# A change to a kernel

A Trainium2 kernel in raw Bass. Each change is traced through the code before it is run; then its result is given, and at the end why.

## The inputs

From the reference program:

~~~python
kernel_name = 'mk_xattn_ffn_d2_seqx_r8_957b13'
~~~

The reference program's inputs, by name, type and shape:

~~~text
x: float32 [4, 256, 256]
ctx_1024: float32 [4, 256, 128]
fside_BxSx2_0: float32 [4, 256, 2]
L0_xattn_Wq: float32 [256, 256]
L0_xattn_Wkv: float32 [128, 512]
L0_xattn_Wout: float32 [256, 256]
L0_xattn_bout: float32 [256]
L0_ffn_router_weight: float32 [16, 256]
L0_ffn_e_bias: float32 [16]
L0_ffn_w_up: float32 [16, 256, 128]
L0_ffn_w_down: float32 [16, 128, 256]
L0_ffn_shared_up: float32 [256, 512]
L0_ffn_shared_down: float32 [512, 256]
L1_xattn_Wq: float32 [256, 256]
L1_xattn_bq: float32 [256]
L1_xattn_Wk: float32 [128, 256]
L1_xattn_bk: float32 [256]
L1_xattn_Wv: float32 [128, 256]
L1_xattn_bv: float32 [256]
L1_xattn_Wkv_dca: float32 [128, 512]
L1_xattn_bkv_dca: float32 [512]
L1_xattn_qn_w: float32 [16]
L1_xattn_qn_b: float32 [16]
L1_xattn_kn_w: float32 [16]
L1_xattn_kn_b: float32 [16]
L1_xattn_kn_dca_w: float32 [16]
L1_xattn_kn_dca_b: float32 [16]
L1_xattn_Wo: float32 [256, 256]
L1_xattn_bo: float32 [256]
L1_ffn_gate_w: float32 [60, 256]
L1_ffn_shared_gate_w: float32 [1, 256]
L1_ffn_w13: float32 [60, 352, 256]
L1_ffn_w2: float32 [60, 256, 176]
L1_ffn_se_gate_up_w: float32 [1408, 256]
L1_ffn_se_down_w: float32 [256, 704]
~~~

## The kernel

This version passes the check below. Parts that the changes do not touch are left out, as marked.

~~~python
from contextlib import ExitStack
import numpy as np
import concourse.bass as bass
from concourse import mybir
from concourse.alu_op_type import AluOpType as ALU
ACT = mybir.ActivationFunctionType
F32 = mybir.dt.float32
BF16 = mybir.dt.bfloat16
U32 = mybir.dt.uint32
AX_X = mybir.AxisListType.X
P = 128
D = 256
KD = D // P
B = 4
S = 256
# ... lines 16 to 51 left out
class Chain:
    def __init__(self, eng, sem, base=0):
        self.eng, self.sem, self.base, self.n = eng, sem, base, 0
    def link(self, ins):
        self.n += 1
        ins.then_inc(self.sem, 1)
        self.eng.wait_ge(self.sem, self.base + self.n)
# ... lines 59 to 64 left out
    def sem(self, name, ctx=None):
        s = (ctx or self.ctx).enter_context(self.nc.semaphore(name))
        if ctx is not None:
            self.stage_sems.append(s)
        return s
# ... lines 70 to 123 left out
def transposed_copy(nc, m, i, bank, dst):
    return nc.scalar.copy(dst[:, :, i * P:(i + 1) * P],
# ... lines 126 to 157 left out
def prep_l0(nc, m, io, block, ctx):
    lay = L0
    def sem(n):
        return m.sem("p0_" + n, ctx)
# ... lines 162 to 169 left out
    step, xn_ready, xt_ps, xt_ready = sem("step"), sem("xn_ready"), sem("xt_ps"), sem("xt_ready")
# ... lines 171 to 176 left out
    ps = m.ps
# ... lines 178 to 244 left out
    def _(dve):
        chain = Chain(dve, step)
# ... lines 247 to 283 left out
    def _(act):
# ... lines 285 to 288 left out
        for i in range(NT):
            act.wait_ge(kv_ps, i + 1)
            nc.scalar.copy(m.v0[:, i, :, 0:lay.hd],
# ... lines 292 to 322 left out
def split_scalar(nc, act, m, splits, split_ps, part_dma, hi_ready, rest_ready, mid_ready):
    def high(s):
# ... lines 325 to 327 left out
        nc.scalar.copy(m.part[:, s % SB, 0, :], m.ps[:, SPLIT_BANKS[s % SB], :]).then_inc(hi_ready, 1)
    high(splits[0])
    for s in splits:
# ... lines 331 to 333 left out
        nc.scalar.copy(m.part[:, s % SB, 1, :], m.rest[:, s % SB, :]).then_inc(mid_ready, 1)
# ... lines 335 to 357 left out
def load_side(eng, m, lay, dst, src, loaded, u, b):
    bt, g = u // lay.groups, u % lay.groups
    GT, hd = G // lay.row_tiles, lay.hd
    for k in range(lay.row_tiles):
        row, dims = k * P // 2, (g * G + k * GT) * hd
        stack = m.stacks[lay.name][src][dims:dims + GT * hd, :, bt * S:(bt + 1) * S]
        eng.dma_start(dst[row:row + lay.rows, b, :, :], stack.rearrange("(h d) j t -> (d j) h t", d=hd)
# ... lines 365 to 378 left out
def attention(nc, m, lay, io, block, w_dram, b_dram, v_bias=None, late=None):
# ... lines 380 to 382 left out
    ps = m.ps
# ... lines 384 to 392 left out
    with ExitStack() as ctx:
        def sem(n):
            return m.sem(lay.name + "a_" + n, ctx)
# ... lines 396 to 410 left out
        s_ps, s_max, step, neg_ready = sem("s_ps"), sem("s_max"), sem("step"), sem("neg_ready")
# ... lines 412 to 616 left out
        def _(dve):
            chain = Chain(dve, step)
# ... lines 619 to 692 left out
        def _(act):
            def maxima_rows(u):
# ... lines 695 to 697 left out
                nc.scalar.copy(negT[:, u % 2, :], ps[0:2 * SH * G, 7, 384:512].bitcast(BF16)
# ... lines 699 to 706 left out
            def copied_sums(gi):
# ... lines 708 to 710 left out
                nc.scalar.copy(sumsT[:, gi % 2, :], ps[:, 6, :]).then_inc(sums_copied, 1)
            def token_copy(c):
# ... lines 713 to 715 left out
                nc.scalar.copy(tok[:, c % 2, :, :].rearrange("p q r -> p (q r)"), ps[:, 7, 0:QT * P]
# ... lines 717 to 754 left out
def route_and_experts_l0(nc, m, io):
    with ExitStack() as ctx:
        def sem(n):
            return m.sem("r0_" + n, ctx)
# ... lines 759 to 769 left out
        ld, step, root_in, root_out, xn_ready, xt_ps, xt_ready, logit_ps, score_ready = (sem(n) for n in (
            "ld", "step", "root_in", "root_out", "xn_ready", "xt_ps", "xt_ready", "logit_ps", "score_ready"))
# ... lines 772 to 793 left out
        ps = m.ps
# ... lines 795 to 824 left out
        def _(pe):
# ... lines 826 to 835 left out
            def outputs(n):
                half, e = n // SH0, n % SH0
                pe.wait_ge(hid_done, n + 1)
                for t in range(4):
                    if half and e == 0:
                        pe.wait_ge(y_copied, t + 1)
                    ins = nc.tensor.matmul(ps[:, 2 + t, 0:D], hid[:, n % 2, t * P:(t + 1) * P], sdown[:, e, :],
                                           start=(e == 0), stop=(e == SH0 - 1))
                ins.then_inc(down_ps, 1)
# ... lines 845 to 855 left out
            for n in range(2 * SH0):
                if n + 1 < 2 * SH0:
                    hidden(n + 1)
                outputs(n)
# ... lines 860 to 963 left out
        def _(act):
# ... lines 965 to 971 left out
            def copied_values(i):
                act.wait_ge(v_ps, i + 1)
                for a in range(1 + i % 2):
                    ins = nc.scalar.copy(m.v1[:, i, :, a * (hd + 1):a * (hd + 1) + hd],
                                         ps[:, 7, a * D:(a + 1) * D].rearrange("p (h e) -> p h e", h=H))
                ins.then_inc(v_copied, 1)
            def copy_half(half):
                act.wait_ge(down_ps, SH0 * (half + 1))
                for t in range(4):
                    if half:
                        act.wait_ge(added, t + 1)
                    nc.scalar.copy(ysh[:, t, :], ps[:, 2 + t, 0:D]).then_inc(y_copied, 1)
# ... lines 984 to 1024 left out
            def queries(n):
# ... lines 1026 to 1029 left out
                if n in (21, 22):
                    p = n - 21
                    act.wait_ge(qh_turned, p + 1)
                    for t in (2 * p, 2 * p + 1):
                        ins = nc.scalar.copy(m.xT[:, :, t * P:(t + 1) * P], ps[:, 6 + p, t % 2 * D:(t % 2 + 1) * D
# ... lines 1035 to 1059 left out
        def _(dve):
            chain = Chain(dve, step)
# ... lines 1062 to 1277 left out
class LateQueries:
    def __init__(self, nc, m, ctx):
        def sem(n):
            return m.sem("lq_" + n, ctx)
# ... lines 1282 to 1286 left out
        (self.step, self.root_in, self.root_out, self.xn_ready, self.turned, self.copied, self.q_ps, self.cent) = (
            sem(n) for n in ("step", "root_in", "root_out", "xn_ready", "turned", "copied", "q_ps", "cent"))
# ... lines 1289 to 1318 left out
    def scalar_copied(self, act, p):
        m = self.m
        act.wait_ge(self.turned, p + 1)
        for t in (2 * p, 2 * p + 1):
            i = TILES + t
            ins = self.nc.scalar.copy(m.xT[:, :, i * P:(i + 1) * P], m.ps[:, 6 + p, t % 2 * D:(t % 2 + 1) * D].rearrange(
# ... lines 1325 to 1392 left out
E1, I1, TOP1 = 60, 176, 4
I1S = 704
CH = -(-I1S // P)
LAST = I1S - (CH - 1) * P
HC = I1 // 2
ROUND = 12
OVER = -(-(T * TOP1 // P) // ROUND) * ROUND
BLOCKS = E1 + OVER
FURTHER = OVER // ROUND
EARLY = 12
RING = 24
PAIRS = EARLY // 2
ROWS = TOP1 * T
HALVES = 2
UNITS = HALVES * CH
MASK_UNIT = 0
TABLE_INSIDE, TABLE_BEHIND, TABLE_AFTER = {6: 0, 7: 2, 8: 5}, {7: 3, 8: 6}, {4: 1, 5: 4, 6: 7}
HBUF, YSH = 3, 3
XBUF, YBUF, FETCH = 11, 4, 8
FETCH_UNIT, FETCH_AT = UNITS - 4, (0, 2, 4, 6, FETCH)
def ring_slot(m, b):
    s = b % RING
    return (m.ew13, m.ew2, s) if s < EARLY else (m.ew13b, m.ew2b, s - EARLY)
def ring_loads(b):
    q, counts = b // 2, 0
    for p in range(q % (RING // 2), q + 1, RING // 2):
        counts += 32 if 2 * p < E1 else 64
    return counts
def load_weights(eng, m, io, b):
    w13, w2, s = ring_slot(m, b)
    sem = m.ew_loaded[b % RING // 2]
    for w, dram in ((w13, "L1_w13"), (w2, "L1_w2")):
        eng.dma_start(w[:, s:s + 2, :, :].rearrange("p a c n -> p a (c n)"), io[dram][b:b + 2, :, :].rearrange(
            "a p n -> p a n")).then_inc(sem, 16)
def load_further(sp, m, io, b):
    for a in (b, b + 1):
        w13, w2, s = ring_slot(m, a)
        o = a - E1
        e = sp.value_load(m.over[0:1, 1 + o:2 + o], min_val=0, max_val=E1 - 1)
        for w, dram in ((w13, "L1_w13"), (w2, "L1_w2")):
            sp.dma_start(w[:, s, :, :].rearrange("p c n -> p (c n)"), io[dram][bass.ds(e, 1), :, :].rearrange(
                "a p n -> p (a n)")).then_inc(m.ew_loaded[b % RING // 2], 16)
def further_blocks(nc, link, m, cmp, over_f, incl):
    v, iota, half = nc.vector, m.iota, OVER // 2
    for a in range(2):
        own = slice(a * half, (a + 1) * half)
        link(v.tensor_tensor(cmp, bcast(incl[:], 1, half), bcast(iota[:, own], 2, E1), ALU.is_le))
        link(v.tensor_reduce(over_f[:, 1 + a * half:1 + (a + 1) * half], cmp, AX_X, ALU.add))
    v.tensor_copy(over_f[:, 0:1], incl[:, E1 - 1:E1])
    link(v.tensor_scalar(cmp[:, 0, 0:OVER], over_f[:, 1:1 + OVER], float(E1 - 1), None, ALU.min))
    v.tensor_copy(m.over[:, 0:1], over_f[0:1, 0:1])
    v.tensor_copy(m.over[:, 1:1 + OVER], cmp[0:1, 0, 0:OVER]).then_inc(m.over_ready, 1)
def fetch_rows(nc, m, b):
    nc.gpsimd.indirect_dma_start(m.xg[:, b % XBUF, :], None, m.x_rows, bass.IndirectOffsetOnAxis(m.token[:, b:b + 1], 0)
                                 ).then_inc(m.x_loaded[b % XBUF], 16)
def route_shared_l1(nc, m, io, block, ctx):
    def sem(n):
        return m.sem("r1_" + n, ctx)
    def sb(n, shape, dt=F32, parts=P):
        return m.sb("r1_" + n, [parts] + shape, dt, ctx)
    NC = E1 + 1
    gw, iota = sb("gw", [KD, NC]), m.iota
    logit, prob = sb("logit", [NT, NC]), sb("prob", [NT, E1])
    top, total = sb("top", [NT]), sb("total", [NT])
    topw, idx8, idxf = sb("topw", [NT, 8]), sb("idx8", [NT, 8], U32), sb("idxf", [NT, 8])
    hot = sb("hot", [TOP1, NT, E1])
    mask_bf = sb("mask_bf", [NT, E1], BF16)
    upper, upper_bf, ones_bf = sb("upper", [P]), sb("upper_bf", [P], BF16), sb("ones_bf", [P], BF16)
    count, marks, extra, incl = sb("count", [E1]), sb("marks", [NT]), sb("extra", [E1]), sb("incl", [E1])
    shift, picked = sb("shift", [E1]), sb("picked", [TOP1, NT])
    slot_of = logit[:, :, 0:E1]
    ones_e = sb("ones_e", [E1])
    dest, turn, blk, low, value = (sb(n, [TOP1, NT]) for n in ("dest", "turn", "blk", "low", "value"))
    at_low, at_blk = sb("at_low", [2, TOP1, P]), sb("at_blk", [2, TOP1, 2 * BLOCKS])
    many = at_blk[:, 0, :, :].rearrange("p j n -> p (j n)")[:, 0:E1 * (NT - 1)].rearrange("p (e n) -> p e n", e=E1)
    over_cmp = at_blk[:].rearrange("p a j n -> p (a j n)")[:, 0:OVER // 2 * E1].rearrange("p (o e) -> p o e", e=E1)
    row_f, empty = at_low[:, 0, 0, 0:BLOCKS], sb("empty", [BLOCKS])
    over_f = sb("over_f", [1 + OVER])
    hid, lin = sb("hid", [HBUF, TILES * P]), sb("lin", [2, TILES * P])
    zeros_bf = sb("zeros_bf", [2 * D], BF16, parts=1)
    ysh = m.xg[:, FETCH:FETCH + YSH, :]
    zero_row = ysh[0:BLOCKS // TOP1, 0, :]
    ld, step, root_in, root_out, xn_ready, xt_ps, xt_ready, logit_ps, logit_ready, exp_in, exp_out = (
        sem(n) for n in ("ld", "step", "root_in", "root_out", "xn_ready", "xt_ps", "xt_ready", "logit_ps",
                         "logit_ready", "exp_in", "exp_out"))
    mask_ready, rank_ps, gate_ready, slot_ready, blk_ready, table_ps, row_ready = (sem(n) for n in (
        "mask_ready", "rank_ps", "gate_ready", "slot_ready", "blk_ready", "table_ps", "row_ready"))
    gu_ps, silu_done, hid_done, y_ps, y_copied, added, zero_set, zero_sent = (sem(n) for n in (
        "gu_ps", "silu_done", "hid_done", "y_ps", "y_copied", "added", "zero_set", "zero_sent"))
    sw_loaded = [sem(f"sw_loaded{c}") for c in range(CH)]
# ... lines 1483 to 1488 stand in the diff
    @block.sync
    def _(sp):
        sp.dma_start(gw[:], io["L1_gates_T"].rearrange("(c p) n -> p c n", p=P)).then_inc(ld, 16)
        sp.dma_start(m.iota[:], io["iota"].partition_broadcast(P)).then_inc(ld, 16)
        sp.dma_start(upper[:], io["upper"]).then_inc(ld, 16)
        sp.dma_start(dest[:], io["dest"]).then_inc(ld, 16)
        sp.dma_start(empty[:], io["empty"].partition_broadcast(P)).then_inc(ld, 16)
        for c in range(CH):
            own = slice(2 * c * P, min(2 * (c + 1) * P, 2 * I1S))
            sp.dma_start(sw13[:, :, own], io["L1_shared_w13"].rearrange("(k p) n -> p k n", p=P)[:, :, own]
                         ).then_inc(sw_loaded[c], 16)
            if c == 1:
                sp.dma_start(sw2[:, 0:CH - 1, :], io["L1_shared_w2"][0:(CH - 1) * P, :].rearrange(
                    "(c p) n -> p c n", p=P)).then_inc(sw2_loaded, 16)
                sp.dma_start(sw2[0:LAST, CH - 1, :], io["L1_shared_w2"][(CH - 1) * P:I1S, :]
                             ).then_inc(sw2_loaded, 16)
        sp.wait_ge(zero_set, 1)
        sp.dma_start(m.x_rows[T:T + BLOCKS // TOP1, :], zero_row).then_inc(zero_sent, 16)
        sp.wait_ge(xn_ready, NT)
        sp.dma_start(m.x_rows[0:T, :].rearrange("(i p) d -> p i d", p=P), m.xn[:]).then_inc(m.x_sent, 16)
        for q in range(PAIRS, RING // 2):
            load_weights(sp, m, io, 2 * q)
    @block.tensor
    def _(pe):
        def gate_up(q):
            h, c = q // CH, q % CH
            if h == 0:
                pe.wait_ge(sw_loaded[c], 16)
            if q >= 2:
                pe.wait_ge(silu_done, q - 1)
            for a in range(2 if c < CH - 1 else 1):
                if a == 1 and q in TABLE_INSIDE:
                    table(TABLE_INSIDE[q])
                own = slice((2 * c + a) * P, (2 * c + a + 1) * P)
                for k in range(KD):
                    ins = nc.tensor.matmul(ps[:, 2 * (q % 2) + a, :], sw13[:, k, own],
                                           m.xT[:, k, h * TILES * P:(h + 1) * TILES * P],
                                           start=(k == 0), stop=(k == KD - 1))
            ins.then_inc(gu_ps, 1)
        def outputs(q):
            h, c = q // CH, q % CH
            rows = P if c < CH - 1 else LAST
            pe.wait_ge(hid_done, q + 1)
            if q == 0:
                pe.wait_ge(sw2_loaded, 32)
            for t in range(TILES):
                if c == 0 and h > 0:
                    pe.wait_ge(y_copied, (h - 1) * TILES + t // 2 * 2 + 2)
                if c == 0 and t % 2 == 0:
                    nc.tensor.matmul(ps[:, 4 + t // 2, :], zeros_bf[:, 0:P], zeros_bf[:], start=True, stop=False)
                nc.tensor.matmul(ps[:, 4 + t // 2, (t % 2) * D:(t % 2 + 1) * D],
                                 hid[0:rows, q % HBUF, t * P:(t + 1) * P], sw2[0:rows, c, :],
                                 start=False, stop=(c == CH - 1 and t % 2 == 1)).then_inc(y_ps, 1)
        def ranks():
            pe.wait_ge(mask_ready, 1)
            for i in range(NT):
                for j in range(i + 1):
                    nc.tensor.matmul(ps[:, 7, i * E1:(i + 1) * E1], (upper_bf if j == i else ones_bf)[:],
                                     mask_bf[:, j, :], start=(j == 0), stop=(j == i))
            for j in range(NT):
                ins = nc.tensor.matmul(ps[:, 6, 0:E1], ones_bf[:], mask_bf[:, j, :],
                                       start=(j == 0), stop=(j == NT - 1))
            ins.then_inc(rank_ps, 1)
        def table(i):
            pe.wait_ge(blk_ready, i + 1)
            for j in range(TOP1):
                ins = nc.tensor.matmul(ps[:, 6, 0:2 * BLOCKS], at_low[:, i % 2, j, :], at_blk[:, i % 2, j, :],
                                       start=(i == 0 and j == 0), stop=(i == NT - 1 and j == TOP1 - 1))
            ins.then_inc(table_ps, 1)
        for i in range(NT):
            pe.wait_ge(xn_ready, i + 1)
            if i >= 2:
                pe.wait_ge(xt_ready, i - 1)
            transpose_tile(nc, m, 4 + i % 2, m.xn[:, i, :]).then_inc(xt_ps, 1)
        pe.wait_ge(xt_ready, NT)
        pe.wait_ge(ld, 80)
        for i in range(NT):
            ins = matmul_tile(nc, ps[:, 6, i * NC:(i + 1) * NC], m.xT, i, gw)
        ins.then_inc(logit_ps, 1)
        gate_up(0)
        gate_up(1)
        for q in range(UNITS):
            if q + 2 < UNITS:
                gate_up(q + 2)
            if q + 2 in TABLE_BEHIND:
                table(TABLE_BEHIND[q + 2])
            if q < UNITS - 1:
                outputs(q)
# ... lines 1577 to 1580 left out
        m.last_outputs = lambda: outputs(UNITS - 1)
    @block.scalar
    def _(act):
        def silu(q):
            b, last = 2 * (q % 2), q % CH == CH - 1
            rows, up = (slice(0, LAST), ps[LAST:2 * LAST, b, :]) if last else (slice(0, P), ps[:, b + 1, :])
            act.wait_ge(gu_ps, q + 1)
            if q >= 2:
                act.wait_ge(hid_done, q - 1)
            if q >= HBUF:
                act.wait_ge(y_ps, TILES * (q - HBUF + 1))
            nc.scalar.activation(hid[rows, q % HBUF, :], ps[rows, b, :], ACT.Silu)
            nc.scalar.copy(lin[rows, q % 2, :], up).then_inc(silu_done, 1)
        def shared_tile(i):
            act.wait_ge(y_ps, TILES * (CH * (i // TILES + 1) - 1) + i % TILES // 2 * 2 + 2)
# ... lines 1596 to 1607 left out
        nc.scalar.activation(m.gate[:], logit[:, :, E1], ACT.Sigmoid).then_inc(gate_ready, 1)
        act.wait_ge(exp_in, 1)
        nc.scalar.activation(hot[:, 1, :, :], hot[:, 0, :, :], ACT.Exp).then_inc(exp_out, 1)
        silu(0)
        silu(1)
        for q in range(2, UNITS):
            silu(q)
# ... lines 1615 to 1617 left out
        def last_copies():
            for t in range(TILES):
                shared_tile(NT - TILES + t)
        m.last_copies = last_copies
    @block.gpsimd
    def _(pool):
        def multiply(q):
            rows = slice(0, P if q % CH < CH - 1 else LAST)
            pool.wait_ge(silu_done, q + 1)
            nc.gpsimd.tensor_tensor(hid[rows, q % HBUF, :], hid[rows, q % HBUF, :], lin[rows, q % 2, :], ALU.mult
                                    ).then_inc(hid_done, 1)
        def add_tile(i):
            pool.wait_ge(y_copied, i + 1)
            nc.gpsimd.tensor_tensor(m.xs[:, i, :], m.xs[:, i, :], ysh[:, i % YSH, :], ALU.add).then_inc(added, 1)
        nc.gpsimd.memset(zero_row, 0.0).then_inc(zero_set, 1)
        for q in range(UNITS):
            multiply(q)
            if q % CH == 1 and q > CH:
                for t in range(TILES):
                    add_tile((q // CH - 1) * TILES + t)
            if q == FETCH_UNIT:
                pool.wait_ge(row_ready, 1)
                pool.wait_ge(m.x_sent, 16)
            if q >= FETCH_UNIT:
                for b in range(FETCH_AT[q - FETCH_UNIT], FETCH_AT[q - FETCH_UNIT + 1]):
                    fetch_rows(nc, m, b)
        for t in range(TILES):
            add_tile(NT - TILES + t)
    @block.vector
    def _(dve):
        chain = Chain(dve, step)
        link, v = chain.link, nc.vector
        layernorm_vector(nc, dve, chain, m, 1e-5, root_in, root_out, xn_ready, True)
        dve.wait_ge(ld, 80)
        v.tensor_copy(upper_bf[:], upper[:])
        v.memset(ones_bf[:], 1.0)
        v.memset(zeros_bf[:], 0.0)
        v.memset(ones_e[:], 1.0)
        v.tensor_scalar(marks[:], iota[:, 1:1 + NT], float(P), None, ALU.mult)
        dve.wait_ge(logit_ps, 1)
        v.tensor_copy(logit[:].rearrange("p i e -> p (i e)"), ps[:, 6, 0:NT * NC]).then_inc(logit_ready, 1)
        dve.wait_ge(logit_ready, 1)
        lg = logit[:, :, 0:E1]
        link(v.tensor_reduce(top[:], lg, AX_X, ALU.max))
        v.tensor_tensor(hot[:, 0, :, :], lg, bcast(top[:], 2, E1), ALU.subtract).then_inc(exp_in, 1)
        dve.wait_ge(exp_out, 1)
        link(v.tensor_reduce(total[:], hot[:, 1, :, :], AX_X, ALU.add))
        link(v.reciprocal(top[:], total[:]))
        link(v.tensor_tensor(prob[:], hot[:, 1, :, :], bcast(top[:], 2, E1), ALU.mult))
        top_indices(nc, link, prob, topw, idx8, idxf)
        for j in range(TOP1):
            ins = v.tensor_tensor(hot[:, j, :, :], bcast(iota[:, 0:E1], 1, NT), bcast(idxf[:, :, j], 2, E1),
                                  ALU.is_equal)
        link(ins)
        v.tensor_tensor(slot_of, hot[:, 0, :, :], hot[:, 1, :, :], ALU.add)
        link(v.tensor_tensor(prob[:], hot[:, 2, :, :], hot[:, 3, :, :], ALU.add))
        v.tensor_tensor(mask_bf[:], slot_of, prob[:], ALU.add).then_inc(mask_ready, 1)
        dve.wait_ge(mask_ready, 1)
        dve.wait_ge(rank_ps, 1)
        link(v.tensor_copy(count[:], ps[:, 6, 0:E1]))
        link(v.tensor_tensor(many, bcast(count[:], 2, NT - 1), bcast(marks[:, 0:NT - 1], 1, E1), ALU.is_gt))
        link(v.tensor_reduce(extra[:], many, AX_X, ALU.add))
        link(v.tensor_tensor_scan(incl[:], ones_e[:], extra[:], 0.0, ALU.mult, ALU.add))
        link(v.tensor_tensor(count[:], incl[:], extra[:], ALU.subtract))
        link(v.tensor_tensor(extra[:], count[:], iota[:, 0:E1], ALU.subtract))
        link(v.tensor_scalar(shift[:], extra[:], float(E1 - 1), float(P), ALU.add, ALU.mult))
        rank = ps[:, 7, 0:NT * E1].rearrange("p (i e) -> p i e", i=NT)
        link(v.tensor_scalar(prob[:], rank, float(P), None, ALU.is_ge))
        link(v.tensor_tensor(slot_of, prob[:], bcast(shift[:], 1, NT), ALU.mult))
        link(v.tensor_tensor(prob[:], slot_of, rank, ALU.add))
        link(v.scalar_tensor_tensor(slot_of, bcast(iota[:, 0:E1], 1, NT), float(P), prob[:], ALU.mult, ALU.add))
        link(v.tensor_tensor(hot[:], hot[:], bcast(slot_of, 1, TOP1), ALU.mult))
        link(v.tensor_reduce(picked[:], hot[:], AX_X, ALU.add))
        link(v.tensor_scalar(value[:], picked[:], 1.0 / P, float(0.5 / P - 0.5), ALU.mult, ALU.add))
        link(v.tensor_scalar(turn[:], value[:], ROUNDER, None, ALU.add))
        link(v.tensor_scalar(blk[:], turn[:], ROUNDER, None, ALU.subtract))
        v.tensor_tensor(value[:], dest[:], blk[:], ALU.subtract)
        v.scalar_tensor_tensor(low[:], blk[:], float(-P), picked[:], ALU.mult, ALU.add).then_inc(slot_ready, 1)
        dve.wait_ge(slot_ready, 1)
        for i in range(NT):
            if i >= 2:
                dve.wait_ge(table_ps, i - 1)
            v.tensor_tensor(at_low[:, i % 2, :, :], bcast(iota[:], 1, TOP1), bcast(low[:, :, i], 2, P), ALU.is_equal)
            for j in range(TOP1):
                for a, val in enumerate((value[:, j, i:i + 1], topw[:, i, j:j + 1])):
                    ins = v.tensor_scalar(at_blk[:, i % 2, j, a * BLOCKS:(a + 1) * BLOCKS], iota[:, 0:BLOCKS],
                                          blk[:, j, i:i + 1], val, ALU.is_equal, ALU.mult)
            ins.then_inc(blk_ready, 1)
        dve.wait_ge(table_ps, NT)
# ... lines 1707 to 1713 stand in the diff
        return m.sem("f2_" + n, ctx)
    xg, x_loaded = m.xg, m.x_loaded
    hot, at_low, at_blk = m.flat
    xgT = at_low.rearrange("p (j d) -> p j d", j=4)
    act_g, hid = (hot[:, a * 2 * I1:(a + 1) * 2 * I1].rearrange("p (j n) -> p j n", j=2) for a in range(2))
    hidT = hot[0:HC, 4 * I1:4 * I1 + 4 * P].rearrange("p (j n) -> p j n", j=2)
    yb = at_blk[:, 0:YBUF * D].rearrange("p (j d) -> p j d", j=YBUF)
    y_sent = [sem(f"y_sent{j}") for j in range(YBUF)]
    xt_ps, xt_done, gu_ps, silu_done, hid_done, ht_ps, ht_done, y_ps, y_done = (sem(n) for n in (
        "xt_ps", "xt_done", "gu_ps", "silu_done", "hid_done", "ht_ps", "ht_done", "y_ps", "y_done"))
    y_settled = sem("y_settled")
    settled_mark = act_g[0:1, 0, 0:1]
# ... lines 1726 to 1753 stand in the diff
            if b >= XBUF:
                pool.wait_ge(xt_ps, b - XBUF + 1)
            fetch_rows(nc, m, b)
        def send(b):
# ... lines 1758 to 1775 stand in the diff
        def turn_x(b):
            pe.wait_ge(x_loaded[b % XBUF], 16 * (b // XBUF + 1))
            if b >= 2:
                pe.wait_ge(xt_done, b - 1)
            for c in range(KD):
                ins = nc.tensor.transpose(ps[:, 6 + b % 2, c * P:(c + 1) * P], xg[:, b % XBUF, c * P:(c + 1) * P],
                                          m.ident[:])
            ins.then_inc(xt_ps, 1)
        def gate_up(b):
            w13, _, s = ring_slot(m, b)
            if b % 2 == 0:
                pe.wait_ge(m.ew_loaded[b % RING // 2], ring_loads(b))
            pe.wait_ge(xt_done, b + 1)
            if b >= 2:
                pe.wait_ge(hid_done, b - 1)
            for c in range(KD):
                ins = nc.tensor.matmul(ps[:, b % 2, 0:2 * I1], xgT[:, b % 4, c * P:(c + 1) * P], w13[:, s, c, :],
                                       start=(c == 0), stop=(c == KD - 1))
            ins.then_inc(gu_ps, 1)
        def turn_hid(b):
            pe.wait_ge(hid_done, b + 1)
            if b >= 2:
                pe.wait_ge(ht_done, b - 1)
            for c in range(2):
                ins = nc.tensor.transpose(ps[0:HC, 2 + b % 2, c * P:(c + 1) * P],
                                          hid[:, b % 2, c * HC:(c + 1) * HC], m.ident[:])
            ins.then_inc(ht_ps, 1)
        def outputs(b):
            _, w2, s = ring_slot(m, b)
            pe.wait_ge(ht_done, b + 1)
            if b == 0:
                pe.wait_ge(m.y_copied, NT)
            if b >= 2:
                pe.wait_ge(y_done, b - 1)
            for c in range(2):
# ... lines 1811 to 1834 stand in the diff
            act.wait_ge(xt_ps, b + 1)
            if b >= 4:
                act.wait_ge(gu_ps, b - 3)
            nc.scalar.copy(xgT[:, b % 4, :], ps[:, 6 + b % 2, 0:D]).then_inc(xt_done, 1)
        def silu(b):
            act.wait_ge(gu_ps, b + 1)
# ... lines 1841 to 1863 stand in the diff
            dve.wait_ge(silu_done, b + 1)
            if b >= 2:
                dve.wait_ge(ht_ps, b - 1)
# ... lines 1867 to 1884 stand in the diff
        return m.sem("cs_" + n)
    fetched = [sem(f"fetched{i}") for i in range(NT)]
    step, total = sem("step"), sem("total")
    tiles = m.y_rows[0:ROWS, :].rearrange("(i p j) d -> i p j d", p=P, j=TOP1)
    out_tiles = out.rearrange("b (i p) d -> (b i) p d", p=P)
    @block.sync
    def _(sp):
        sp.wait_ge(y_settled, 1)
        for i in range(0, NT, 2):
            sp.dma_start(yt[i], tiles[i]).then_inc(fetched[i], 16)
        for i in range(NT):
            sp.wait_ge(total, i + 1)
            sp.dma_start(out_tiles[i], m.xs[:, i, :]).then_inc(m.stored, 16)
        sp.wait_ge(m.stored, 16 * NT)
    @block.scalar
    def _(act):
        act.wait_ge(y_settled, 1)
        for i in range(1, NT, 2):
            act.dma_start(yt[i], tiles[i]).then_inc(fetched[i], 16)
    @block.vector
    def _(dve):
        link = Chain(dve, step).link
        for i in range(NT):
            dve.wait_ge(fetched[i], 16)
            link(nc.vector.tensor_tensor(yt[i][:, 0:2, :], yt[i][:, 0:2, :], yt[i][:, 2:4, :], ALU.add))
            link(nc.vector.tensor_tensor(m.xs[:, i, :], m.xs[:, i, :], yt[i][:, 0, :], ALU.add))
            nc.vector.tensor_tensor(m.xs[:, i, :], m.xs[:, i, :], yt[i][:, 1, :], ALU.add).then_inc(total, 1)
def build(nc, io, out):
    with ExitStack() as ctx:
        m = Mem(nc, ctx)
        m.xs = m.sb("xs", [P, NT, D])
        m.xn = m.sb("xn", [P, NT, D])
        m.xT = m.sb("xT", [P, KD, T])
        m.bn = m.sb("bn", [P, NT, 6])
        m.mv = m.sb("mv", [P, NT, 2])
        m.rstd = m.sb("rstd", [P, 4, NT])
        m.ident = m.sb("ident", [P, P])
        m.ident_bf = m.sb("ident_bf", [P, P], BF16)
        m.ones_row = m.sb("ones_row", [1, P])
        m.comb = m.sb("comb", [P, NT, E0])
        m.gate = m.sb("gate", [P, NT])
        m.ew13 = m.sb("ew13", [P, EARLY, KD, 2 * I1])
        m.ew2 = m.sb("ew2", [HC, EARLY, 2, D])
        m.ew_loaded = [m.sem(f"ew_loaded{j}") for j in range(RING // 2)]
        m.x_sent, m.stored = m.sem("x_sent"), m.sem("stored")
        m.part_dma = {lay.name: [m.sem(f"{lay.name}_part_dma{b}") for b in range(SB)] for lay in (L0, L1)}
        m.loaded0 = [m.sem(f"l0_loaded{b}") for b in range(UNIT_BUFS[L0.name])]
        m.ones_ld = {lay.name: m.sem(lay.name + "_ones_ld") for lay in (L0, L1)}
        m.row, m.row_w = m.sb("row", [P, BLOCKS], U32), m.sb("row_w", [P, BLOCKS])
        m.over = m.sb("over", [1, 1 + OVER], U32)
        m.x_rows = nc.dram_tensor("x_rows", [T + BLOCKS // TOP1, D], F32, kind="Internal").ap()
        m.y_rows = nc.dram_tensor("y_rows", [ROWS + BLOCKS, D], F32, kind="Internal").ap()
        m.ps = ctx.enter_context(nc.psum_tensor("ps", [P, 8, 512], F32))
        m.stacks = {lay.name: {n: nc.dram_tensor(f"{lay.name}_{n}_stacks", [D, PARTS, T], BF16, kind="Internal").ap()
                               for n in ("q", "k")} for lay in (L0, L1)}
        with ExitStack() as scope:
            m.ctxT = m.sb("ctxT_sb", [CD, T], ctx=scope)
            m.k_tm = m.sb("k_tm", [P, NT, D], ctx=scope)
            m.q_tm = m.sb("q_tm", [P, NT, D], ctx=scope)
            m.attn = m.sb("attn", [P, NT, D], ctx=scope)
            m.rest = m.sb("rest", [P, SB, SW], ctx=scope)
            m.part = m.sb("part", [P, SB, 3, SW], BF16, ctx=scope)
            m.v1 = m.sb("v1", [P, NT, L1.heads, L1.vw], ctx=scope)
            m.norm_T, m.vb_T = m.sb("norm_T", [P, 6], ctx=scope), m.sb("vb_T", [P, KD], ctx=scope)
            with ExitStack() as layer:
                m.v0 = m.sb("v0", [P, NT, L0.heads, L0.hd + 1], ctx=layer)
                m.qs0, m.ks0 = (m.sb(n, stack_shape(L0), BF16, layer) for n in ("l0_qs", "l0_ks"))
                with nc.Block() as block:
                    prep_l0(nc, m, io, block, layer)
                    attention(nc, m, L0, io, block, io["L0_xattn_Wout"], io["L0_xattn_bout"])
            m.old_sems, m.stage_sems = m.stage_sems, []
            with ExitStack() as early:
                m.qw = m.sb("qw", [P, KD + 1, D], ctx=early)
                with ExitStack() as layer:
                    m.f0_w = m.sb("f0_w", [P, WSLOTS, KD * I0 + D], ctx=layer)
                    m.f0_up = m.f0_w[:, :, 0:KD * I0].rearrange("p j (c n) -> p j c n", c=KD)
                    m.f0_down = m.f0_w[:, :, KD * I0:KD * I0 + D]
                    m.f0_loaded = [m.sem(f"f0_loaded{j}", layer) for j in range(WSLOTS)]
                    route_and_experts_l0(nc, m, io)
                m.old_sems, m.stage_sems = m.old_sems + m.stage_sems, []
# ... lines 1965 to 1971 left out
        with ExitStack() as scope:
            m.ew13b = m.sb("ew13b", [P, RING - EARLY, KD, 2 * I1], ctx=scope)
            m.ew2b = m.sb("ew2b", [HC, RING - EARLY, 2, D], ctx=scope)
            m.iota = m.sb("iota", [P, P], ctx=scope)
            m.xg = m.sb("xg", [P, XBUF, D], ctx=scope)
            m.x_loaded = [m.sem(f"x_loaded{j}") for j in range(XBUF)]
# ... lines 1978 to 1984 left out
def host_layout(inputs):
# ... lines 1986 to 2009 left out
    io["L1_gates_T"] = np.concatenate([io.pop("L1_ffn_gate_w"), io.pop("L1_ffn_shared_gate_w")]).T.copy()
    gate_up, down = io.pop("L1_ffn_se_gate_up_w"), io.pop("L1_ffn_se_down_w")
    cuts = [slice(a * I1S + c * P, a * I1S + min((c + 1) * P, I1S)) for c in range(CH) for a in range(2)]
    io["L1_shared_w13"] = np.concatenate([gate_up[own] for own in cuts]).T.copy()
    io["L1_shared_w2"] = down.T.copy()
    io["L1_w13"] = rows_together(io.pop("L1_ffn_w13").transpose(0, 2, 1), P)
    io["L1_w2"] = rows_together(io.pop("L1_ffn_w2").transpose(0, 2, 1), HC)
    dest = np.arange(ROWS, dtype=np.float32).reshape(NT, P, TOP1) - ROWS
    io["dest"] = np.ascontiguousarray(dest.transpose(1, 2, 0))
    io["empty"] = np.arange(ROWS, ROWS + BLOCKS, dtype=np.float32)
# ... lines 2020 to 2032 left out
~~~

## The check

Each version is built for the chip and then run in the instruction-level simulator with its race detector on. The run must end, and the outputs must be finite and agree with the reference within bounds. A version can fail by a data race, a semaphore race, a deadlock, NaN or inf, wrong values, a read of memory that it has not written, or a refusal by the build. The simulator fills memory that was never written with NaN and refuses most reads of bytes that still belong to an earlier tile. The race detector takes semaphore waits and drains, with what follows from them, as order. Queue order serves between TensorE's matmuls and transposes, except in the row-tile case below; on another engine it does not order a compute instruction's write after an earlier compute instruction's read, whatever the distance. It also counts as data races, when nothing orders them, two engines on one PSUM bank and 32-partition quadrant, reads included; two matmuls from different row tiles of one tiling mode into one bank and quadrant; and two Pool instructions in which different Q7 cores both read or both write the same 16 partitions, the cores being counted from each operand's start partition. A wait on an engine's compute instruction covers its earlier compute instructions. Most reads of SBUF or PSUM bytes last written under another tensor's name are refused, padding included.

## Change 1, to the kernel above

~~~diff
--- before.py
+++ after.py
@@ -1483,6 +1483,7 @@
     sw2_loaded = sem("sw2_loaded")
     sw13, sw2 = sb("sw13", [KD, 2 * I1S]), sb("sw2", [CH, D])
     m.over_ready, m.shared_read, m.y_copied, m.added = sem("over_ready"), silu_done, y_copied, added
+    m.table_read = sem("table_read")
     m.token = empty[:].bitcast(U32)
     m.flat = [t[:].rearrange("p a b c -> p (a b c)") for t in (hot, at_low, at_blk)]
     ps = m.ps
@@ -1707,7 +1708,7 @@
         link(v.tensor_tensor(row_f, ps[:, 6, 0:BLOCKS], empty[:], ALU.add))
         link(v.tensor_copy(m.row[:], row_f))
         v.tensor_scalar(m.token[:], m.row[:], 2, None, ALU.logical_shift_right).then_inc(row_ready, 1)
-        v.tensor_copy(m.row_w[:], ps[:, 6, BLOCKS:2 * BLOCKS])
+        v.tensor_copy(m.row_w[:], ps[:, 6, BLOCKS:2 * BLOCKS]).then_inc(m.table_read, 1)
         further_blocks(nc, link, m, over_cmp, over_f, incl)
 def routed_l1(nc, m, io, block, ctx, out):
     def sem(n):
@@ -1726,28 +1727,35 @@
     flat = m.ew13b[:].rearrange("p s c n -> p (s c n)")
     yt = [flat[:, i * TOP1 * D:(i + 1) * TOP1 * D].rearrange("p (j d) -> p j d", j=TOP1) for i in range(NT)]
     ps = m.ps
-    def all_rounds(eng, run, settled=lambda last: None):
+    def all_rounds(eng, ahead, step):
+        for b in range(E1 - ahead):
+            step(b, E1)
         eng.wait_ge(m.over_ready, 1)
         blocks = eng.value_load(m.over[0:1, 0:1], min_val=0, max_val=OVER)
-        run(0, E1)
         def further(r):
-            if r < FURTHER:
-                with eng.If(blocks > r * ROUND):
-                    run(E1 + r * ROUND, E1 + (r + 1) * ROUND)
-                    further(r + 1)
-                    settled(E1 + (r + 1) * ROUND)
+            end = E1 + r * ROUND
+            if r == FURTHER:
+                for b in range(end - ahead, end):
+                    step(b, end)
+                return
+            with eng.If(blocks > r * ROUND):
+                for b in range(end - ahead, end + ROUND - ahead):
+                    step(b, end + ROUND)
+                further(r + 1)
+            with eng.Else():
+                for b in range(end - ahead, end):
+                    step(b, end)
         further(0)
-        settled(E1)
     @block.sync
     def _(sp):
-        def loads(first, last):
-            for b in range(max(first, RING), last, 2):
+        def load(b, end):
+            if b >= RING and b % 2 == 0:
                 sp.wait_ge(y_ps, b - RING + 2)
                 if b < E1:
                     load_weights(sp, m, io, b)
                 else:
                     load_further(sp, m, io, b)
-        all_rounds(sp, loads)
+        all_rounds(sp, 0, load)
     @block.gpsimd
     def _(pool):
         def fetch(b):
@@ -1758,18 +1766,15 @@
             pool.wait_ge(y_done, b + 1)
             nc.gpsimd.indirect_dma_start(m.y_rows, bass.IndirectOffsetOnAxis(m.row[:, b:b + 1], 0),
                                          yb[:, b % YBUF, :], None).then_inc(y_sent[b % YBUF], 16)
-        def run(first, last):
-            for b in range(first, last):
-                if b + FETCH < BLOCKS:
-                    fetch(b + FETCH)
-                send(b)
-        def settled(last):
-            for b in range(last, min(last + FETCH, BLOCKS)):
-                pool.wait_ge(x_loaded[b % XBUF], 16 * (b // XBUF + 1))
-            for b in range(last - YBUF, last):
-                pool.wait_ge(y_sent[b % YBUF], 16 * (b // YBUF + 1))
+        def step(b, end):
+            if b + FETCH < end:
+                fetch(b + FETCH)
+            send(b)
+            if b == end - 1:
+                for a in range(end - YBUF, end):
+                    pool.wait_ge(y_sent[a % YBUF], 16 * (a // YBUF + 1))
         pool.wait_ge(m.added, NT)
-        all_rounds(pool, run, settled)
+        all_rounds(pool, FETCH, step)
         nc.gpsimd.memset(settled_mark, 0.0).then_inc(y_settled, 1)
     @block.tensor
     def _(pe):
@@ -1811,24 +1816,23 @@
                 ins = nc.tensor.matmul(ps[:, 4 + b % 2, 0:D], hidT[:, b % 2, c * P:(c + 1) * P], w2[:, s, c, :],
                                        start=(c == 0), stop=(c == 1))
             ins.then_inc(y_ps, 1)
-        def run(first, last):
-            if first == 0:
-                for b in range(3):
-                    turn_x(b)
-                m.last_outputs()
-                pe.wait_ge(m.shared_read, UNITS)
-            gate_up(first)
-            gate_up(first + 1)
-            turn_hid(first)
-            for b in range(first, last):
-                if b + 3 < BLOCKS:
-                    turn_x(b + 3)
-                if b + 2 < last:
-                    gate_up(b + 2)
-                if b + 1 < last:
-                    turn_hid(b + 1)
-                outputs(b)
-        all_rounds(pe, run)
+        def step(b, end):
+            if b + 3 < end:
+                turn_x(b + 3)
+            if b + 2 < end:
+                gate_up(b + 2)
+            if b + 1 < end:
+                turn_hid(b + 1)
+            outputs(b)
+        pe.wait_ge(m.table_read, 1)
+        for b in range(3):
+            turn_x(b)
+        m.last_outputs()
+        pe.wait_ge(m.shared_read, UNITS)
+        gate_up(0)
+        gate_up(1)
+        turn_hid(0)
+        all_rounds(pe, 3, step)
     @block.scalar
     def _(act):
         def copy_x(b):
@@ -1841,23 +1845,21 @@
             if b >= 2:
                 act.wait_ge(hid_done, b - 1)
             nc.scalar.activation(act_g[:, b % 2, :], ps[:, b % 2, 0:I1], ACT.Silu).then_inc(silu_done, 1)
-        def run(first, last):
-            if first == 0:
-                for b in range(3):
-                    copy_x(b)
-                m.last_copies()
-            silu(first)
-            silu(first + 1)
-            for b in range(first, last):
-                act.wait_ge(ht_ps, b + 1)
-                if b >= 2:
-                    act.wait_ge(y_ps, b - 1)
-                nc.scalar.copy(hidT[:, b % 2, :], ps[0:HC, 2 + b % 2, 0:2 * P]).then_inc(ht_done, 1)
-                if b + 3 < BLOCKS:
-                    copy_x(b + 3)
-                if b + 2 < last:
-                    silu(b + 2)
-        all_rounds(act, run)
+        def step(b, end):
+            act.wait_ge(ht_ps, b + 1)
+            if b >= 2:
+                act.wait_ge(y_ps, b - 1)
+            nc.scalar.copy(hidT[:, b % 2, :], ps[0:HC, 2 + b % 2, 0:2 * P]).then_inc(ht_done, 1)
+            if b + 3 < end:
+                copy_x(b + 3)
+            if b + 2 < end:
+                silu(b + 2)
+        for b in range(3):
+            copy_x(b)
+        m.last_copies()
+        silu(0)
+        silu(1)
+        all_rounds(act, 3, step)
     @block.vector
     def _(dve):
         def multiply(b):
@@ -1867,18 +1869,17 @@
             nc.vector.tensor_tensor(hid[:, b % 2, :], act_g[:, b % 2, :], ps[:, b % 2, I1:2 * I1], ALU.mult
                                     ).then_inc(hid_done, 1)
         m.clear_sems(dve)
-        def run(first, last):
-            multiply(first)
-            multiply(first + 1)
-            for b in range(first, last):
-                if b + 2 < last:
-                    multiply(b + 2)
-                dve.wait_ge(y_ps, b + 1)
-                if b >= YBUF:
-                    dve.wait_ge(y_sent[b % YBUF], 16 * (b // YBUF))
-                nc.vector.tensor_scalar(yb[:, b % YBUF, :], ps[:, 4 + b % 2, 0:D], m.row_w[:, b:b + 1], None,
-                                        ALU.mult).then_inc(y_done, 1)
-        all_rounds(dve, run)
+        def step(b, end):
+            if b + 2 < end:
+                multiply(b + 2)
+            dve.wait_ge(y_ps, b + 1)
+            if b >= YBUF:
+                dve.wait_ge(y_sent[b % YBUF], 16 * (b // YBUF))
+            nc.vector.tensor_scalar(yb[:, b % YBUF, :], ps[:, 4 + b % 2, 0:D], m.row_w[:, b:b + 1], None,
+                                    ALU.mult).then_inc(y_done, 1)
+        multiply(0)
+        multiply(1)
+        all_rounds(dve, 2, step)
     combine_and_store(nc, m, block, yt, y_settled, out)
 def combine_and_store(nc, m, block, yt, y_settled, out):
     def sem(n):
~~~

### Trace

1. The diff, hunk by hunk.
 - `m.table_read`: one new semaphore in `route_shared_l1`.
 - The `m.row_w` copy out of bank 6 now increments it.
 - `all_rounds(eng, ahead, step)`: block steps for `b < E1 - ahead` come before the `over_ready` wait and the `value_load`. Each round is an `If` with an `Else`, and the last `ahead` steps stand behind the branch.
 - SP: `load(b, end)`, with ahead 0.
 - Pool: `step` fetches only below `end`; the `y_sent` waits move to `b == end - 1`; the `x_loaded` waits go. Ahead is `FETCH`.
 - PE: `step`, a prologue behind `table_read`, ahead 3. It touches banks 0 to 7.
 - Act: the same shape, on `xgT`, `act_g`, `hidT`; ahead 3.
 - DVE: `multiply(0)`, `multiply(1)`, then steps with ahead 2, on `hid` and `yb`.

2. The constants. B=4 and S=256 give T=1024 and NT=8. Then T*TOP1/P=32, so OVER=36, BLOCKS=96, FURTHER=3, UNITS=12. Rounds end at 60, 72, 84 and 96.

3. Does every block get exactly one step? For ahead 3, the first loop runs b=0..56. With no overflow, the `Else` at r=0 runs 57..59 with end 60. With 5 extra blocks, the `If` runs 57..68 with end 72, and the inner `Else` runs 69..71. With more than 24, the branches reach r=3, where end=96 and the tail is 93..95. For ahead 8 the pieces are 0..51, 52..63, 64..75, 76..87, 88..95. For ahead 2 the first loop stops at 57 and the tails are two steps long. No block is skipped or doubled. In the first loop `b + ahead < E1` always holds, so a look-ahead never crosses an end not yet known.

4. SP has ahead 0: 0..59, then 60..71 under `If`; its `Else` body is empty. An empty body needs no instruction. How the builder lowers `eng.Else()` is not printed, so nothing rests on it. Load b=24 waits `y_ps >= 2` and b=58 waits 36; these loads do not use `m.over`. `load_further` reads `m.over` only after `over_ready`. For b=60, `ring_loads` counts pairs 6, 18, 30: 32+32+64=128 increments, which is what the two ordinary loads and one further load give. PE waits for exactly 128.

5. Removing the early `over_ready` wait exposes every order it used to give. First, PSUM bank 6: can `turn_x(0)` write it while DVE reads the table? The Trainium skill's PSUM page makes two engines on one bank and quadrant an error. PE has `pe.wait_ge(m.table_read, 1)` ahead of `turn_x(0)`. The increment is on the last bank-6 read, `v.tensor_copy(m.row_w[:], ps[:, 6, BLOCKS:2 * BLOCKS])`, and covers the earlier reads of banks 6 and 7. `further_blocks` reads no PSUM. Closed.

6. Can that wait hang? The copy needs `table_ps` at NT, and PE issues the tables in its earlier program; some calls stand in left-out lines 1577 to 1580. The old `over_ready` wait at this same PE position required a later DVE instruction, so `table_read` asks strictly less. No cycle.

7. SBUF `at_low`: `xgT` fills all 1024 elements, and `row_f` is elements 0..95 of it. Act no longer waits `over_ready` before `copy_x(0)`. Act waits `xt_ps >= 1`, which follows PE's `table_read` wait. DVE's read of `row_f` in `link(v.tensor_copy(m.row[:], row_f))` precedes the incrementing copy. PE's own reads of `at_low` in `table` precede `turn_x`, with completion in program order by the TensorE page. Closed.

8. SBUF `at_blk`: `over_cmp` uses 18*60=1080 elements while `yb` covers 1024. `further_blocks` ends with `v.tensor_copy(m.over[:, 1:1 + OVER], cmp[0:1, 0, 0:OVER])`, reading elements 0..35 on partition 0. `step(0)` later writes `yb[:, 0, :]` over them. Does a same-engine write now follow a read with no wait? DVE queue order is not enough, and the `table_read` copy is before this read. But `multiply(0)` stands after the read and increments `hid_done`. PE's `turn_hid(0)` waits `hid_done >= 1`, Act waits `ht_ps`, PE's `outputs(0)` waits `ht_done >= 1`, and DVE waits `y_ps >= 1` before writing `yb`. A wait on `multiply(0)` covers earlier DVE instructions. Closed by `dve.wait_ge(y_ps, b + 1)`. Later slots of `yb` come after the same wait.

9. `hot` becomes `act_g`, `hid` and `hidT`. Its last old read, the reduce into `picked`, is linked, long before `table_read`. `further_blocks` does not touch `hot`. So `multiply(0)` and `silu(0)` before `over_ready` write nothing still being read.

10. `m.row_w` is now read by `step(0)` with no `over_ready` wait on DVE. The VectorE page warns that a same-engine read-after-write with no semaphore reads stale. `multiply(0)` waits `silu_done`, which follows `gu_ps`, which follows PE's wait on `table_read`; that increment sits on the `row_w` write itself. Ordered.

11. Pool: `m.token` and `m.row` are covered by the earlier `pool.wait_ge(row_ready, 1)`, since the `m.row` copy is linked before the token instruction that increments it. `m.added` at NT still precedes `fetch(8)`, which overwrites the first `ysh` slot. All good.

12. Fetch counts: the route part fetches 0..7. Steps 0..51 fetch 8..59, and steps 52..63 of a taken round fetch 60..71. In an `Else`, b=52..59 fetch nothing. PE turns exactly the blocks below end, waiting `16 * (b // XBUF + 1)`. No fetch is left unread, so the removed `x_loaded` drain has nothing to drain.

13. The final `y_sent`: `b == end - 1` is true only in a tail, since the `If` pieces stop 8 short of their end. At end 60, blocks 56..59 wait 16*15=240 on the four semaphores; earlier sends on each slot count toward this. At end 96 the value is 384. The memset of `settled_mark` in `act_g` follows `y_done` of the last block, hence DVE's reads and, through `silu_done`, Act's writes. PE's reads of `ew13b` precede it through `y_ps`, so `yt` may be refilled.

14. Cross-round progress at 60: PE step 57 does `turn_x(60)`, `gate_up(59)`, `turn_hid(58)`, `outputs(57)`. Act step 57 copies x of 60 after `ht_ps >= 58`, already issued in PE step 56. PE step 58 does `gate_up(60)`, needing `xt_done` 61, `hid_done` 59 and the SP load that waits `y_ps >= 38`. DVE did `multiply(58)` in step 56. Pool issued `fetch(60)` in step 52, with `xt_ps >= 50`. None waits on a later step. `over_ready` needs only DVE work that precedes `multiply(0)`.

15. The new semaphore has one increment, on DVE, and one wait, at 1, on PE. `clear_sems` is in left-out lines; nothing printed shows a clash.

16. Weighing: no fault was found. The riskiest new access is DVE's `yb` write over `over_cmp` without `over_ready`; `dve.wait_ge(y_ps, b + 1)`, reached through `hid_done`, closes it. The bank-6 reuse is closed by `table_read`. What stays open is the unseen lowering of `Else` and the unseen `clear_sems`. The forecast is that the version passes.

Verdict before the run: it passes the check (chance of passing: 83 in 100).

### Result

The version passed the check. It also gave the right result on a Trainium2 chip.

## Why change 1 passed

A near version failed with a data race:

~~~text
PsumBankConflict: PSUM bank conflict (core 0): PE WRITE(ps) and the earlier DVE READ(ps) both use PSUM bank 6, partitions 0-31, and nothing orders them: the earlier instruction is DVE instruction #990 and engine PE is only synchronized with DVE instructions through #989.
Prior Instruction I-7360 : DVE TensorCopy out=[dt.float32@row_w_set:[[96, 128], [1, 96]]] in=[dt.float32@ps_set+3168:[[4096, 128], [1, 96]]] 
[cut]
~~~

From that version to this one:

~~~diff
--- before.py
+++ after.py
@@ -1484,4 +1484,5 @@
     sw13, sw2 = sb("sw13", [KD, 2 * I1S]), sb("sw2", [CH, D])
     m.over_ready, m.shared_read, m.y_copied, m.added = sem("over_ready"), silu_done, y_copied, added
+    m.table_read = sem("table_read")
     m.token = empty[:].bitcast(U32)
     m.flat = [t[:].rearrange("p a b c -> p (a b c)") for t in (hot, at_low, at_blk)]
@@ -1708,5 +1709,5 @@
         link(v.tensor_copy(m.row[:], row_f))
         v.tensor_scalar(m.token[:], m.row[:], 2, None, ALU.logical_shift_right).then_inc(row_ready, 1)
-        v.tensor_copy(m.row_w[:], ps[:, 6, BLOCKS:2 * BLOCKS])
+        v.tensor_copy(m.row_w[:], ps[:, 6, BLOCKS:2 * BLOCKS]).then_inc(m.table_read, 1)
         further_blocks(nc, link, m, over_cmp, over_f, incl)
 def routed_l1(nc, m, io, block, ctx, out):
@@ -1728,8 +1729,8 @@
     ps = m.ps
     def all_rounds(eng, ahead, step):
+        for b in range(E1 - ahead):
+            step(b, E1)
         eng.wait_ge(m.over_ready, 1)
         blocks = eng.value_load(m.over[0:1, 0:1], min_val=0, max_val=OVER)
-        for b in range(E1 - ahead):
-            step(b, E1)
         def further(r):
             end = E1 + r * ROUND
@@ -1824,4 +1825,5 @@
                 turn_hid(b + 1)
             outputs(b)
+        pe.wait_ge(m.table_read, 1)
         for b in range(3):
             turn_x(b)
~~~

The easiest place to break was PSUM bank 6. The earlier kernel entered `all_rounds(pe, run)` through the `over_ready` wait, so `turn_x(0)` ran after DVE had finished with the table. Change 1 puts the PE prologue ahead of `all_rounds`, and `turn_x(0)` transposes into `ps[:, 6 + b % 2, ...]`, bank 6, where DVE still reads the weights for `m.row_w`.

The line that keeps this right is `pe.wait_ge(m.table_read, 1)`, met by the `.then_inc(m.table_read, 1)` on that copy.

The near version lacks the semaphore, the increment and the wait. Its message names the pair: a PE write to `ps` and DVE instruction #990, the `TensorCopy` into `row_w_set`, on bank 6, partitions 0-31, with PE "only synchronized with DVE instructions through #989". Likely #989 is the `m.token` shift: it increments `row_ready`, Pool waits for that before its fetches, and `turn_x(0)` waits `x_loaded`. That chain stops one instruction short of the `row_w` copy.

The deciding rule is in the check and the message, and the Trainium skill's PSUM page agrees: two engines on one bank and quadrant need an order, reads included. `over_ready`, raised later in `further_blocks`, can then be awaited later, because the reuse of `at_blk` as `yb` is ordered through `hid_done`, `ht_ps`, `ht_done` and `y_ps`.

The trace in hindsight. The forecast was right. Step 5 decided it: it asked about bank 6 and closed the question with `pe.wait_ge(m.table_read, 1)`, the order the near version lacked. Step 16 ranked the `yb` reuse as riskier, while the near run broke at bank 6, which that step also names as closed.

The recount agrees on 128 increments for block 60, the piece bounds for ahead 2, 3 and 8, 1080 against 1024 elements, and 240 and 384 for `y_sent`.

Step 4 on `Else` met code that is not printed; step 6 on the table calls and step 15 on `clear_sems` met left-out code. The pass settles these for the path taken; no run shown says how many further rounds were taken, so the others count as not run.

To carry over. When a change moves TensorE work ahead of a wait that had covered another engine's PSUM reads, find the last such read of each bank the moved work writes and check that a wait reaches that very instruction, not the one before it.
